# A change to a kernel

A Trainium2 kernel in raw Bass. Each change is traced through the code before it is run; then its result is given, and at the end why.

## The kernel

This version passes the check below. Parts that the changes do not touch are left out, as marked.

~~~python
import concourse.bass as bass
from concourse import mybir
from contextlib import ExitStack
P = 128
SG = 8
def network(nc, a, out, N, E):
    fp32, i32, bf16 = mybir.dt.float32, mybir.dt.int32, mybir.dt.bfloat16
    ALU, ACT = mybir.AluOpType, mybir.ActivationFunctionType
# ... lines 9 to 14 stand in the diff
    R3 = a["L3_gnn_W_r"].shape[0]
    NR = a["L3_gnn_rule_ids"].shape[0]
    TE = -(-E // P)
    TN = -(-N // P)
    SLOTS = -(-(TE + TN - 1) // (2 * SG)) * 2 * SG
    G = SLOTS // SG
    SC = -(-SLOTS // P)
    NT = TN + 1
    assert NT % 2 == 0 and SLOTS - (TE + TN - 1) <= 1 and G % 2 == 0
    M = NT // 2
    C = NT * D
    ELAST = E - (TE - 1) * P
    NLAST = N - (TN - 1) * P
    EPS = 1e-5
    ctx = ExitStack()
    with ctx:
        def sb(name, shape, dt=fp32):
            return ctx.enter_context(nc.sbuf_tensor(name, shape, dt))
# ... lines 33 to 42 left out
        table3_d = dram("table3", (NT * P, R3 * 2 * D))
        drel_d = dram("slot_node", (SLOTS, P), bf16)
        ea_slot_d = dram("edge_attr_by_slot", (SLOTS, P * ED))
        src_d = dram("tile_source", (SC * P, P))
        W = D + 1
        PIECES = (16, 16, 12, 8)
        FIRST = [sum(PIECES[:c]) for c in range(len(PIECES))]
        START = [SG * f for f in FIRST]
        ROWS_OF = [SG * n for n in PIECES]
        flat = sb("flat", [P, SLOTS * D])
        values = flat[:, 0:2 * P * W].rearrange("p (s d) -> p s d", d=W)
        taken = [0]
        def early(rows_, shape, dt=fp32):
            n = 1
            for k in shape:
# ... lines 58 to 64 stand in the diff
                return x
            names = "abcd"[:len(shape)]
            return x.rearrange(f"p ({' '.join(names)}) -> p {' '.join(names)}", **dict(zip(names, shape)))
        PLACES = 64
        got = early(P, [PLACES * W])
        ident = sb("ident", [P, P])
# ... lines 71 to 76 left out
        fill_i = early(1, [2 * P], i32)
        zero_i = early(1, [P], i32)
# ... lines 79 to 95 left out
        rule_ids = sb("rule_ids", [NR, 1], i32)
        rule_rows = sb("rule_rows", [NR, D])
        ruleT = sb("ruleT", [D, NR])
        key_rule = sb("key_rule", [P, NR])
        rel_sum = sb("rel_sum", [P, R3])
        rel_key = sb("rel_key", [P, R3, D])
        def row(name, t0=0, t1=NT):
            return rows[:, ROWS.index(name), :].unsqueeze(1).broadcast_to([P, t1 - t0, D])
        dst_rows = early(P, [SC, P], i32)
        reach_i = sb("reach_i", [P, SC], i32)
        reach = sb("reach", [P, SC])
        slot_t = sb("slot_t", [P, SC])
        slot_n = sb("slot_n", [P, SC])
# ... lines 109 to 121 stand in the diff
        xs = sb("xs", [P, NT, D])
        h = sb("h", [P, NT, D])
        uvT = sb("uvT", [P, 3 * C])
        u = uvT[:, 0:C].rearrange("p (t d) -> p t d", d=D)
        v = uvT[:, C:2 * C].rearrange("p (t d) -> p t d", d=D)
        hT = uvT[:, 2 * C:3 * C].rearrange("p (m k) -> p m k", k=P)
# ... lines 128 to 133 left out
        qn_room = sb("qn", [P, (NT - 1) * (D + NR) + P])
        qn = qn_room[:, 0:NT * (D + NR)].rearrange("p (t c) -> p t c", c=D + NR)
        h_parts = uvT[:, 0:3 * C // 2].bitcast(bf16).rearrange("p (a t d) -> p a t d", a=3, d=D)
        h_rest = uvT[:, 3 * C // 2:5 * C // 2].rearrange("p (t d) -> p t d", d=D)
        RING = 4
        TG = -(-TE // SG)
# ... lines 140 to 149 stand in the diff
        ea_room = early(P, [2 * SG * ED])
        ea = ea_room.rearrange("p (b k) -> p b k", b=2)
        tile_idx1 = ea_room[:, 0:TE].bitcast(i32)
# ... lines 153 to 159 stand in the diff
        base = sb("base", [P, SC * P])
        rule_e = sb("rule_e", [P, P, NR])
        pack = early(P, [SC, 4, P], i32)
        dprev = early(P, [SC, P], i32)
        dnext = early(P, [SC, P], i32)
        work = [early(P, [SC, P]) for _ in range(3)]
        drel_rows = early(P, [SC, P // 2]).bitcast(bf16)
        ps = ctx.enter_context(nc.psum_tensor("ps", [P, 4096], fp32))
        acc = ps[:, 0:2048]
        aux = ps[:, 2048:4096]
# ... lines 170 to 180 left out
        PICK, CH = 3, 5
        BINS, BIN = 2 * TN // CH, CH * PICK * P // 2
        assert TN % CH == 0 and src_oh_at + BINS * BIN <= taken[0] and 2 * PICK * P <= M * P
        src_oh = flat[:, src_oh_at:src_oh_at + BINS * BIN].bitcast(bf16).rearrange("p (q t k) -> p q t k", q=BINS, t=CH)
        src_row = uT.rearrange("p m k -> p (m k)")[:, 0:2 * PICK * P].rearrange("p (b k) -> p b k", b=2)
        top, fore, back = [sb(name, [P, P]) for name in ("top", "fore", "back")]
        carry_f = sb("carry_f", [1, P + 1])
        carry_b = sb("carry_b", [1, P + 1])
        carry_col = sb("carry_col", [P, 2])
        drop = sb("drop", [1, 1])
# ... lines 191 to 199 stand in the diff
        bqk = early(P, [NR])
        b23 = early(P, [D])
        mean_col = early(P, [1])
        pre = early(P, [NT, D])
        pre2 = early(P, [NT, D])
        src_rows = early(P, [SC, P])
        HALVES = ((0, 16), (16, NT))
        assert 8 < M <= 16 and M * P + 2 * NR * M <= 2048
        def pair(name):
            return paired[:, PAIRS.index(name), :]
        def part(x, t0, t1):
            return x[:, t0:t1, :]
        PITCH, SHIFT = 73, 3
# ... lines 213 to 218 stand in the diff
        assert KEPT + WIDE - W + ROWS_OF[LAST] * WIDE <= 2 * P * W
        padded = flat[:, KEPT + WIDE - W:KEPT + WIDE - W + ROWS_OF[LAST] * WIDE]
        padded_rows = padded.rearrange("p (s d) -> p s d", d=WIDE)
        def room_of(n):
            return SHIFT + PITCH * n - ASIDE * (n % 7 == 6)
        assert ASIDE <= WIDE - W and all(room_of(n) // 512 == (room_of(n) + WIDE - 1) // 512 for n in range(NT))
        qr_ps = [ps[:, 2048 + 1024 * k:2048 + 1024 * (k + 1)].rearrange("p (q s c) -> p q s c", q=2, s=4) for k in range(2)]
        assert QR <= P
# ... lines 227 to 229 left out
        def tiles(x):
            return x[:, 0:C].rearrange("p (t d) -> p t d", t=NT)
        S = {}
        def s(name):
            if name not in S:
                S[name] = sem(name)
            return S[name]
        for name in ("init", "const", "scratch", "x_in", "weights", "dst_in", "dve"):
            s(name)
        gat = [s(f"gathered{b}") for b in range(RING)]
        tile_gat = [s(f"tiles_gathered{b}") for b in range(TRING)]
# ... lines 241 to 245 left out
        NB = G // RING
        assert G % RING == 0
        def loaded(engine, row_, largest):
            _, values_ = nc.values_load_multi_w_load_instructions(
                row_, engines=[engine], min_val=0, max_val=largest,
                skip_runtime_bounds_check_because="counted on the chip from the destinations")
            return values_
        def slot_tiles(engine, g):
# ... lines 254 to 259 stand in the diff
        def picks_of(k):
# ... lines 261 to 268 stand in the diff
            for g in range(G):
                step(g, g % RING, G - g)
        def landed(eng, l, g, b):
            eng.wait_ge(gat[b], ((l - 2) * NB + 1) * PER + (g - b) * (PER // RING))
        BIG, FAR = 1e38, 2.0 ** 20
        def chunk(eng, c, step):
            for lg in range(PIECES[c]):
                step(FIRST[c] + lg, lg, lg % RING, PIECES[c] - lg)
        def summed(c, lg, left):
# ... lines 278 to 281 left out
            if c == 2:
                once = PIECES[c] - RING
# ... lines 284 to 313 left out
        for j, name in enumerate(ROWS):
# ... lines 315 to 319 left out
        def _(sp):
            full = (TE - 1) * P
            sp.dma_start(xs[:, 0:TN - 1, :], a["x"][0:(TN - 1) * P, :].rearrange("(t p) d -> p t d", p=P)).then_inc(s("x_in"), 16)
            sp.wait_ge(s("xs_clear"), 1)
            sp.dma_start(xs[0:NLAST, TN - 1, :], a["x"][(TN - 1) * P:N, :]).then_inc(s("x_in"), 16)
            sp.dma_start(dst_rows[:, 0:SC - 1, :], a["dst"][0:(SC - 1) * P * P].rearrange("(c p k) -> p c k", p=P, k=P)).then_inc(s("dst_in"), 16)
# ... lines 326 to 332 stand in the diff
                sp.dma_start(tile_pack[TE - 1 - (SC - 1) * P:TE - (SC - 1) * P, j, SC - 1, 0:ELAST], a[name][full:E].unsqueeze(0)).then_inc(s("tiles_in"), 16)
            dflat = dst_d.rearrange("t k -> (t k)")
            sp.dma_start(dflat[1:E + 1].rearrange("(p k) -> p k", k=E // 16), a["dst"].rearrange("(p k) -> p k", k=E // 16)).then_inc(s("scratch"), 16)
            for j, name in enumerate(("src", "dst", "edge_type_16", "edge_type_8")):
                sp.dma_start(pack_d[0:TE - 1, j * P:(j + 1) * P], a[name][0:full].rearrange("(t k) -> t k", k=P)).then_inc(s("scratch"), 16)
                sp.dma_start(pack_d[TE - 1:TE, j * P:j * P + ELAST], a[name][full:E].unsqueeze(0)).then_inc(s("scratch"), 16)
            for j, f in enumerate((zero_i, fill_i, zero_i, zero_i)):
                sp.dma_start(pack_d[TE - 1:TE, j * P + ELAST:(j + 1) * P], f[0:1, 0:P - ELAST]).then_inc(s("scratch"), 16)
            for q in range(2):
                sp.dma_start(w0[q * D:(q + 1) * D], a["L0_gnn_weight"].rearrange("r i o -> i r o")).then_inc(s("w0_in"), 16)
            def table_out(l, n, b, table):
                sp.wait_ge(s("tabA"), NT * l + n + 1)
                sp.wait_ge(s("tabB"), NT * l + n + 1)
                sp.dma_start(table[bass.ds(n * P, P), :], stage[:, b, :]).then_inc(tab[b], 16)
# ... lines 347 to 354 left out
            sp.dma_start(ea_d[E:TE * P, :].rearrange("n d -> (n d)").unsqueeze(0), zeros[0:1, :].unsqueeze(1).broadcast_to([1, (TE * P - E) * ED // 512, 512])).then_inc(s("ea_scratch"), 16)
            sp.wait_ge(s("work"), 1)
            for c in range(SC):
                sp.dma_start(drel_d[START[c]:START[c] + ROWS_OF[c], :], drel_rows[0:ROWS_OF[c], c, :]).then_inc(s("drel_out"), 16)
            sp.wait_ge(s("tile_work"), 1)
# ... lines 360 to 362 left out
            for c in range(SC):
                sp.wait_ge(s("ea_taken"), 16 * (c + 1))
                sp.dma_start(ea_slot_d[START[c]:START[c] + ROWS_OF[c], :], ea_rows[0:ROWS_OF[c], :]).then_inc(s("ea_slot_out"), 16)
            def plain_table(src_, table, signal, count):
                for k, (t0, t1) in enumerate(HALVES):
                    sp.wait_ge(s(signal), count + k)
                    sp.dma_start(table[t0 * P:t1 * P, :].rearrange("(t p) d -> p t d", p=P), part(src_, t0, t1)).then_inc(s("plain_table_out"), 16)
# ... lines 370 to 376 left out
            for q in range(2, PICKS):
                sp.wait_ge(s("src_oh"), TN // CH * (q - 1))
# ... lines 379 to 383 left out
            def drow_in(k, g, b):
                sp.wait_ge(s("ohT"), k * G + g + 1)
# ... lines 386 to 397 left out
            sp.dma_start(out[HALVES[1][0] * P:(TN - 1) * P, :].rearrange("(t p) d -> p t d", p=P), xs[:, HALVES[1][0]:TN - 1, :]).then_inc(s("stored"), 16)
            sp.dma_start(out[(TN - 1) * P:N, :], xs[0:NLAST, TN - 1, :]).then_inc(s("stored"), 16)
            sp.wait_ge(s("stored"), 48)
        @block.gpsimd
        def _(pool):
            nc.gpsimd.iota(iota_n[:], pattern=[[1, P]], base=0, channel_multiplier=0, allow_small_or_imprecise_dtypes=True).then_inc(s("const"), 1)
            nc.gpsimd.iota(iota_tile[:], pattern=[[P, SC]], base=0, channel_multiplier=1, allow_small_or_imprecise_dtypes=True).then_inc(s("const"), 1)
            for c in range(SC):
                nc.gpsimd.iota(iota_slot[:, c:c + 1], pattern=[[1, 1]], base=START[c], channel_multiplier=1, allow_small_or_imprecise_dtypes=True).then_inc(s("const"), 1)
            nc.gpsimd.iota(iota_p[:], pattern=[[1, 1]], base=0, channel_multiplier=1, allow_small_or_imprecise_dtypes=True).then_inc(s("const"), 1)
            nc.gpsimd.iota(iota_node[:], pattern=[[P, NT]], base=0, channel_multiplier=1, allow_small_or_imprecise_dtypes=True).then_inc(s("const"), 1)
            nc.gpsimd.memset(ident[:], 0.0).then_inc(s("ident0"), 1)
# ... lines 410 to 415 left out
            pool.dma_start(dflat[E + 1:(TE + 1) * P].unsqueeze(0), fill_i[0:1, 0:(TE + 1) * P - E - 1]).then_inc(s("scratch_fill"), 16)
# ... lines 417 to 420 left out
            for c in range(SC):
                n = min(P, SLOTS - START[c])
                at_ = bass.IndirectOffsetOnAxis(ap=slot_ti[0:n, c:c + 1], axis=0)
                nc.gpsimd.indirect_dma_start(pack[0:n, c, :, :].rearrange("p a k -> p (a k)"), None, pack_d[:, :], at_).then_inc(s("packed"), 16)
                nc.gpsimd.indirect_dma_start(dprev[0:n, c, :], None, dst_d[:, :], at_).then_inc(s("packed"), 16)
                nc.gpsimd.indirect_dma_start(dnext[0:n, c, :], None, dst_d[:, :], at_, element_offset=2).then_inc(s("packed"), 16)
            def gather(l, g, table, dest, idx):
                b = g % RING
                for j in range(SG):
                    at_ = bass.IndirectOffsetOnAxis(ap=idx[:, g * SG + j:g * SG + j + 1], axis=0)
                    nc.gpsimd.indirect_dma_start(dest[:, b, j, :], None, table, at_).then_inc(gat[b], 16)
            pool.wait_ge(s("tables_made"), 1)
# ... lines 433 to 439 stand in the diff
                if g >= TRING:
                    pool.wait_ge(s("used"), g - TRING + 3 + 3)
                gather_tiles(0, g, table0_d.rearrange("n (r d) -> (n r) d", d=D), lambda p: got0[:, p, 0:D], tile_idx0)
                if g in TAKE_EA:
# ... lines 444 to 447 left out
                    nc.gpsimd.indirect_dma_start(ea_rows[0:ROWS_OF[c], :], None, ea_d.rearrange("(t e) d -> t (e d)", e=P),
                                                 bass.IndirectOffsetOnAxis(ap=slot_ti[0:ROWS_OF[c], c:c + 1], axis=0)).then_inc(s("ea_taken"), 16)
            pool.wait_ge(s("weights"), NW)
            nc.gpsimd.indirect_dma_start(rule_rows[:], None, a["L3_gnn_rule_emb"][:, :],
                                         bass.IndirectOffsetOnAxis(ap=rule_ids[:, 0:1], axis=0)).then_inc(s("rule_rows"), 16)
            pool.wait_ge(s("plain_table_out"), 32)
            for g in range(TG):
                if g >= TRING:
                    pool.wait_ge(s("used"), G + g - TRING + 3 + 3)
                gather_tiles(1, g, table1_d[:, :], lambda p: got0[:, p, 0:D], tile_idx1)
            pool.wait_ge(s("plain_table_out"), 64)
            for g in range(G):
                if g >= RING:
                    pool.wait_ge(s("used"), 2 * G + g - RING + 3)
# ... lines 462 to 474 stand in the diff
            chain = [0]
            def link(ins):
                chain[0] += 1
                ins.then_inc(s("dve"), 1)
                dve.wait_ge(s("dve"), chain[0])
            V.memset(xs[:, TN - 1:NT, :], 0.0).then_inc(s("xs_clear"), 1)
# ... lines 481 to 485 left out
            V.memset(tile_pack[:, :, SC - 1, :], 0).then_inc(s("init"), 1)
            def stage_free(eng, l, n):
                before = l * len(range(n % 4, NT, 4)) + n // 4
                if before:
                    eng.wait_ge(tab[n % 4], 16 * before)
# ... lines 491 to 499 left out
            def deviation(between=None):
# ... lines 501 to 504 left out
                V.tensor_scalar(var[:], var[:], 1.0 / D, EPS, ALU.mult, ALU.add).then_inc(s("var"), 1)
# ... lines 506 to 512 left out
            def rectified():
                deviation()
                for t0, t1 in HALVES:
                    V.scalar_tensor_tensor(part(h, t0, t1), part(v, t0, t1), 0.0, each(std, t0, t1), ALU.max, ALU.mult).then_inc(s("h"), 1)
# ... lines 517 to 526 left out
            link(V.memset(pack[:, SC - 1, :, :], 0))
            dve.sem_inc(s("pack_clear"), 1)
            dve.wait_ge(s("reach_row"), 1)
            for c in range(SC):
                link(V.tensor_scalar(work[0][:, :, :].rearrange("p c k -> p (c k)"), aux[:, 1024:1024 + SC * P], iota_slot[:, c:c + 1], None, ALU.is_lt, ALU.add, accum_out=slot_t[:, c:c + 1]))
            link(V.tensor_copy(slot_ti[:], slot_t[:]))
            link(V.tensor_scalar(reach_i[:], slot_ti[:], PLACES - 1, None, ALU.bitwise_and))
            link(V.tensor_scalar(slot_place[:], reach_i[:], float(W), None, ALU.mult))
            link(V.tensor_tensor(slot_n[:], iota_slot[:], slot_t[:], ALU.subtract))
            V.tensor_scalar(slot_n128[:], slot_n[:], float(P), None, ALU.mult).then_inc(s("slot_t"), 1)
            for n in range(EARLY):
                table_half(n)
# ... lines 539 to 546 stand in the diff
            V.memset(zeros[:], 0.0).then_inc(s("init_w"), 1)
            V.memset(w1c[:], 0.0).then_inc(s("init_w"), 1)
            V.memset(paired, 0.0).then_inc(s("init_w"), 1)
            V.memset(wqk, 0.0).then_inc(s("init_w"), 1)
# ... lines 551 to 559 stand in the diff
            link(V.tensor_scalar(valid[:], work[2], 0.0, None, ALU.is_ge))
            link(V.tensor_scalar(seg_start[:], work[2], float(P - 1), None, ALU.is_le))
            link(V.tensor_tensor(valid[:], valid[:], seg_start[:], ALU.mult))
            for seg, other in ((seg_start, dprev), (seg_end, dnext)):
                link(V.tensor_tensor(seg[:], dst_, other, ALU.not_equal))
                link(V.tensor_tensor(seg[:], seg[:], valid[:], ALU.mult))
# ... lines 566 to 572 stand in the diff
            dve.sem_inc(s("tables_made"), 1)
            def segment_bounds():
                link(V.tensor_scalar(valid[:], valid[:], 2.0 * BIG, -BIG, ALU.mult, ALU.add))
                link(V.tensor_scalar(seg_start[:], seg_start[:], -BIG, None, ALU.mult))
                link(V.tensor_scalar(seg_end[:], seg_end[:], -BIG, None, ALU.mult))
                for c in range(SC):
                    V.tensor_tensor_scan(open_s[:, c, :], zeros[:, 0:P], seg_start[:, c, :], 0.0, ALU.add, ALU.min)
                    link(V.tensor_tensor_scan(open_e[:, c, ::-1], zeros[:, 0:P], seg_end[:, c, ::-1], 0.0, ALU.add, ALU.min))
                link(V.tensor_scalar(aside[:, 0:1], slot_n[:, LAST:SC], 6.0, float(ASIDE), ALU.is_equal, ALU.mult))
                for n in range(13, NT, 7):
                    link(V.tensor_scalar(drop_b[:], slot_n[:, LAST:SC], float(n), float(ASIDE), ALU.is_equal, ALU.mult))
                    link(V.tensor_tensor(aside[:, 0:1], aside[:, 0:1], drop_b[:], ALU.add))
# ... lines 585 to 596 stand in the diff
                link(V.tensor_scalar(low_b[:, 0], low_b[:, 0], FAR, None, ALU.add))
                for c in range(1, SC):
                    link(V.tensor_scalar(held[:, 0, c - 1, :], iota_node[:], low_b[:, 0, c:c + 1], carried[:, c:c + 1], ALU.is_equal, ALU.mult))
                link(V.tensor_scalar(held[:, 1], held[:, 0], -1.0, 1.0, ALU.mult, ALU.add))
                link(V.memset(carry_f[:], -BIG))
                link(V.memset(carry_b[:], -BIG))
            def onehots(g, b):
                for j in range(SG):
                    last = V.tensor_scalar(oh[:, b, j, :], iota_n[:], drel[:, bass.ds(g * SG + j, 1)], None, ALU.is_equal)
                last.then_inc(s("oh"), 1)
            def onehots_T(k, g, b):
                dve.wait_ge(drows[b], (k * G // 2 + 1) * 16 + (g - b) * 8)
                V.tensor_scalar(ohT[:, b], drow[:, b], iota_p[:, 0:1], None, ALU.is_equal).then_inc(s("ohT"), 1)
            def first_layer():
                for g in range(G):
                    dve.wait_ge(s("used"), g + 1)
                    onehots(g, g % 2)
            def sources(q, b):
                dve.wait_ge(srcs[b], 8 * (q - b) + 16)
                for c in range(TN // CH):
                    dve.wait_ge(s("src_used"), TN // CH * q + c + 1)
                    for k in range(CH):
                        last = V.tensor_scalar(src_oh[:, 5 * b + c, k, :], src_row[:, b], iota_node[:, CH * c + k:CH * c + k + 1], None, ALU.is_equal)
                    last.then_inc(s("src_oh"), 1)
            def picked(q, b):
                dve.wait_ge(s("src_used"), TN // CH * (q + 3))
                first = ((q + 1) * 2 * SG + 2 * SG - PICK) % PLACES
                V.tensor_reduce(got0[:, first:first + PICK, 0:D], picked_ps[b].rearrange("p k a d -> p k d a"), AX, ALU.add).then_inc(s("picked"), 1)
            def mean_layer():
                for i in range(G // 2):
# ... lines 627 to 629 left out
                    dve.wait_ge(s("used"), G + 2 * i + 1)
# ... lines 631 to 633 left out
                    dve.wait_ge(s("used"), G + 2 * i + 2)
# ... lines 635 to 640 left out
            dve.wait_ge(s("used"), 2 + G)
# ... lines 642 to 696 left out
            V.tensor_tensor(h_parts[:, 2], h_rest, h_parts[:, 1], ALU.subtract).then_inc(s("qn"), 1)
# ... lines 698 to 703 left out
            dve.wait_ge(s("used"), 2 + 2 * G)
            for t0, t1 in HALVES:
                V.tensor_tensor(part(u, t0, t1), part(tiles(acc), t0, t1), each(rcnt, t0, t1), ALU.mult).then_inc(s("u"), 1)
# ... lines 707 to 730 left out
            def before2(g, b):
                dve.wait_ge(s("eb_ps"), g + 1)
                onehots_T(0, g, b)
                dve.wait_ge(s("used"), 2 * G + g + 1)
# ... lines 735 to 744 left out
            dve.wait_ge(s("used"), 2 + 3 * G)
# ... lines 746 to 759 left out
            for n in range(NT):
                dve.wait_ge(s("node_mm"), 17 + (n >= HALVES[1][0]))
                stage_free(dve, 1, n)
                V.tensor_tensor(stage[:, n % 4, :].rearrange("p (r q d) -> p r q d", q=2, d=D)[:, :, 1, :],
                                aux[:, n * D:(n + 1) * D].unsqueeze(1).broadcast_to([P, R3, D]), rel_key[:], ALU.add).then_inc(s("tabA"), 1)
            for k, (t0, t1) in enumerate(HALVES):
                dve.wait_ge(s("node_mm"), 19 + k)
                V.tensor_tensor(qn[:, t0:t1, 0:D], part(tiles(aux), t0, t1), row("L3_gnn_Wq_bias", t0, t1), ALU.add).then_inc(s("qn"), 1)
            V.tensor_tensor(qn[:, :, D:QR], aux[:, M * P:M * P + NT * NR].rearrange("p (t r) -> p t r", r=NR),
                            bqk.unsqueeze(1).broadcast_to([P, NT, NR]), ALU.add).then_inc(s("qn"), 1)
            def before3(g, b):
# ... lines 771 to 782 stand in the diff
                dve.wait_ge(s("used"), 3 * G + w + 1)
                for j in range(SG):
                    last = V.tensor_scalar(oh[:, b % 2, j, :], iota_n[:], drel[:, bass.ds(w * SG + j, 1)], base[:, bass.ds(w * SG + j, 1)], ALU.is_equal, ALU.mult)
                last.then_inc(s("oh"), 1)
            def last_weights_of(k):
                w = FIRST[LAST] + k
                dve.wait_ge(s("used"), 3 * G + (w + 1 if k < 2 else FIRST[LAST] + 2 if k < 4 else w - 1))
                for j in range(SG):
                    last = V.tensor_scalar((oh, ohT)[k % 4 // 2][:, k % 2, j, :], iota_n[:], drel[:, bass.ds(w * SG + j, 1)], base[:, bass.ds(w * SG + j, 1)], ALU.is_equal, ALU.mult)
                last.then_inc(s("oh"), 1)
# ... lines 793 to 800 left out
            def mix(c):
# ... lines 802 to 826 left out
                V.tensor_scalar(prob[:, 0:n, :], prob[:, 0:n, :], 0.0, None, ALU.min).then_inc(s("exp_in"), 1)
# ... lines 828 to 831 left out
                if c:
# ... lines 833 to 835 left out
                    dve.wait_ge(s("used"), 2 + 3 * G + FIRST[c])
# ... lines 837 to 840 left out
            dve.sem_inc(s("scored"), 2)
            dve.sem_inc(s("prod"), 2)
# ... lines 843 to 848 left out
            dve.wait_ge(s("used"), 2 + 4 * G)
# ... lines 850 to 860 left out
        def _(act):
            A = nc.scalar
            roots, moved, squares = [0], [0], [0]
            def root():
                for t0, t1 in HALVES:
                    squares[0] += 1
                    act.wait_ge(s("centred"), squares[0])
                    A.activation(part(u, t0, t1), part(v, t0, t1), ACT.Square).then_inc(s("squared"), 1)
                roots[0] += 1
                act.wait_ge(s("var"), roots[0])
                A.activation(std[:], var[:], ACT.Sqrt).then_inc(s("std"), 1)
            def take_transposed(dest):
                for m in range(0, M, 4):
                    n = min(4, M - m)
                    act.wait_ge(s("T_ps"), moved[0] + 1)
                    A.copy(dest[:, m:m + n, :], tp[moved[0] % 2][:, 0:n * P].rearrange("p (m k) -> p m k", m=n)).then_inc(s("T_sb"), 1)
# ... lines 877 to 883 left out
            for n in range(NT):
# ... lines 885 to 888 left out
                if n >= EARLY:
                    act.wait_ge(s("tab_ps"), 2 * n + 1)
                    A.copy(stage[:, n % 4, 0:512], acc[:, at_:at_ + 512]).then_inc(s("tabA"), 1)
                act.wait_ge(s("tab_ps"), 2 * n + 2)
                A.copy(stage[:, n % 4, 512:1024], acc[:, at_ + 512:at_ + 1024]).then_inc(s("tabB"), 1)
# ... lines 894 to 896 left out
            for k, (t0, t1) in enumerate(HALVES):
                act.wait_ge(s("elu_in"), 1 + k)
                A.activation(part(v, t0, t1), part(v, t0, t1), ACT.Exp).then_inc(s("elu_exp"), 1)
            root()
            take_transposed(hT)
            def take_ea(g, b):
                act.wait_ge(s("eaT_ps"), g + 3)
                act.wait_ge(s("eb_ps"), g + 1)
                A.copy(eaT[:, b % 2], tp[b % 2][:, 0:2 * P].rearrange("p (q k) -> p q k", q=2)).then_inc(s("eaT_sb"), 1)
            def step2(g, b, left):
# ... lines 907 to 909 left out
                act.wait_ge(s("used"), 2 * G + g + 1)
                A.activation(msg[:, b % 2], got1[:, b], ACT.Silu).then_inc(s("silu"), 1)
# ... lines 912 to 914 left out
            act.wait_ge(s("used"), 2 + 3 * G)
            t0, t1 = HALVES[1]
            A.copy(part(u, t0, t1), part(tiles(acc), t0, t1)).then_inc(s("u_second"), 1)
            take_transposed(uT)
            for k, (t0, t1) in enumerate(HALVES):
                act.wait_ge(s("silu_in"), 1 + k)
                A.activation(part(u, t0, t1), part(v, t0, t1), ACT.Silu).then_inc(s("silu_out"), 1)
# ... lines 922 to 925 left out
            for n in range(NT):
                act.wait_ge(s("tab_ps"), 2 * NT + n + 1)
                stage_free(1, n)
                A.copy(stage[:, n % 4, :].rearrange("p (r q d) -> p r q d", q=2, d=D)[:, :, 0, :],
# ... lines 930 to 943 stand in the diff
                if c == LAST:
                    act.wait_ge(s("used"), 2 + 3 * G + FIRST[LAST - 1])
                    A.copy(flat[:, KEPT:KEPT + WIDE - W], zeros[:, 0:WIDE - W])
                    for lg in range(PIECES[LAST]):
                        A.copy(padded_rows[:, lg * SG:(lg + 1) * SG, W:WIDE], zeros[:, 0:SG * (WIDE - W)].rearrange("p (s d) -> p s d", s=SG))
                    A.activation(padded_rows[:, :, D:W], zeros[:, 0:ROWS_OF[LAST]].unsqueeze(2), ACT.Copy, bias=1.0).then_inc(s("padding"), 1)
                chunk(act, c, step3(c))
                act.wait_ge(s("exp_in"), c + 1)
                if c:
                    A.activation(drop[:], drop[:], ACT.Exp, scale=float(D) ** -0.5).then_inc(s("drop"), 1)
                A.activation(prob[:, 0:n, :], prob[:, 0:n, :], ACT.Exp, scale=float(D) ** -0.5).then_inc(s("exp_out"), 1)
            root()
        @block.tensor
        def _(pe):
            T = nc.tensor
# ... lines 959 to 963 left out
            pe.sem_inc(s("qr_ps"), 2)
            pe.sem_inc(s("src_used"), 2 * TN // CH)
            pe.wait_ge(s("const"), 9)
            pe.wait_ge(s("reach"), 1)
            for c in range(SC):
                last = T.matmul(aux[:, 1024 + c * P:1024 + (c + 1) * P], reach[:, c:c + 1].broadcast_to([P, P]), ident[:], start=True, stop=True)
            last.then_inc(s("reach_row"), 1)
            def node_transposes(src, *ready):
                for m in range(0, M, 4):
# ... lines 973 to 976 left out
                    for j in range(m, min(M, m + 4)):
                        last = T.transpose(tp[moved[0] % 2][:, (j - m) * P:(j - m + 1) * P], part(src, 2 * j, 2 * j + 2).rearrange("p t d -> p (t d)"), ident[:])
                    last.then_inc(s("T_ps"), 1)
                    moved[0] += 1
            def node_products(dest, lhs, w, more=None):
                for k, (t0, t1) in enumerate(HALVES):
                    pe.wait_ge(s("T_sb"), moved[0] - (2, 0)[k])
                    for m in range(t0 // 2, t1 // 2):
                        last = T.matmul(dest[:, m * P:(m + 1) * P], lhs[:, m, :], w, start=True, stop=True)
                        if more is not None:
                            last = T.matmul(dest[:, M * P + 2 * NR * m:M * P + 2 * NR * (m + 1)], lhs[:, m, :], more, start=True, stop=True)
                    last.then_inc(s("node_mm"), 1)
# ... lines 989 to 1006 left out
            def sum_into_nodes(b, n, rows_):
                for j in range(SG):
                    last = T.matmul(acc[:, bass.ds(n[j] * D, D)], oh[:, b, j, :], rows_[:, j, :], start=False, stop=True, skip_group_check=True)
                last.then_inc(s("used"), 1)
            def pick(q, b):
                pe.wait_ge(s("picked"), q + 1)
                for c in range(TN // CH):
                    pe.wait_ge(s("src_oh"), TN // CH * q + c + 1)
                    for k in range(CH):
                        t = CH * c + k
                        for j in range(PICK):
                            last = T.matmul(picked_ps[b][:, j], src_oh[:, 5 * b + c, k, j * P:(j + 1) * P], h_parts[:, :, t, :],
                                            start=(t == 0 and j % 2 == 0), stop=(t == TN - 1), skip_group_check=True)
                    last.then_inc(s("src_used"), 1)
            def gathered_sums(l):
                pitch, shift, width = ((PITCH, SHIFT, W), (D, 0, D))[l]
                def step(g, b, left):
# ... lines 1024 to 1026 left out
                    place = slot_places(PE_, g)
                    pe.wait_ge(s("oh"), l * G + g + 1)
# ... lines 1029 to 1032 left out
                    for j in range(SG):
                        last = T.matmul(acc[:, bass.ds(n[j] * pitch + shift, width)], oh[:, b % 2, j, :], got[:, bass.ds(place[j], width)],
                                        start=False, stop=True, skip_group_check=True)
                    last.then_inc(s("used"), 1)
# ... lines 1037 to 1043 left out
            for c in range(SC):
                T.transpose(aux[0:1, START[c]:START[c] + P], slot_n[:, c:c + 1], ident[:])
                last = T.transpose(aux[0:1, 512 + START[c]:512 + START[c] + P], slot_place[:, c:c + 1], ident[:])
            last.then_inc(s("rows_ps"), 1)
            for n in range(EARLY, LATE):
                table_ps(0, n)
            def rows_to_columns(j, rows_, first):
                for c in range(SC):
                    last = T.transpose(aux[:, 512 * j + first[c]:512 * j + first[c] + P], rows_[:, c, :], ident[:])
# ... lines 1053 to 1063 stand in the diff
            pe.wait_ge(s("tabB"), NT)
            pe.wait_ge(s("tables_made"), 1)
            rows_to_columns(0, work[0], START)
            clear_sums()
            pe.wait_ge(s("bounds"), 1)
# ... lines 1069 to 1074 stand in the diff
            pe.wait_ge(s("bounds"), 2)
            T.matmul(aux[:, 1536:1536 + 2 * SC], low_T[:].broadcast_to([2 * SC, P]), ident[0:2 * SC, 0:2 * SC], start=True, stop=True).then_inc(s("bounds_ps"), 1)
            gathered_sums(0)
            node_transposes(h[:], *both("h", 3))
# ... lines 1079 to 1081 left out
            for q, rows_ in enumerate((wl_rows, wr_rows)):
                T.transpose(aux[:, q * D:(q + 1) * D], rows_[:].rearrange("o q i -> o (q i)"), ident[0:D, 0:D])
            T.transpose(aux[0:D, 128:128 + P], w2, ident[:])
            T.transpose(aux[:, 256:256 + P], pair("wq"), ident[:])
            pe.wait_ge(s("rule_rows"), 16)
            T.matmul(aux[0:D, 1024:1024 + NR], rule_rows[:], ident[0:NR, 0:NR], start=True, stop=True)
            pe.wait_ge(s("rel_sum"), 1)
            for r in range(R3):
                last = T.matmul(aux[:, 512 + r * D:512 + (r + 1) * D], rel_sum[0:D, r:r + 1].broadcast_to([D, P]), wk2[:], start=True, stop=True)
            last.then_inc(s("prep_ps"), 1)
# ... lines 1092 to 1094 left out
            T.matmul(aux[:, 1664:1664 + NR], wk3[:].rearrange("p q d -> p (q d)"), ruleT[:], start=True, stop=True).then_inc(s("prep_ps"), 1)
            pe.wait_ge(s("prep"), 2)
            T.matmul(aux[:, 1024:1024 + NR], wqT, key_rule[:], start=True, stop=True)
            T.matmul(aux[:, 1024 + NR:1024 + 2 * NR], bq_col.broadcast_to([D, P]), key_rule[0:D, :], start=True, stop=True).then_inc(s("prep_ps"), 1)
            pe.wait_ge(s("prep"), 3)
            node_products(aux, hT, pair("wr"))
            pe.wait_ge(s("qn"), 1)
# ... lines 1102 to 1114 left out
            def ea_T(g, b):
                pe.wait_ge(eas[b % 2], 16 + (g - b % 2) * 8)
                for q in range(2):
                    last = T.transpose(tp[b % 2][:, q * P:(q + 1) * P], ea[:, b % 2, q * P:(q + 1) * P], ident[:])
                last.then_inc(s("eaT_ps"), 1)
            def edges2(g, b, n):
                pe.wait_ge(s("ohT"), g + 3)
                pe.wait_ge(s("eaT_sb"), g + 1)
                for q in range(2):
                    T.matmul(eb[b % 2][:, 256 * q:256 * q + 256], eaT[:, b % 2, q, :], w1c.rearrange("p s d -> p (s d)"), start=True, stop=False, skip_group_check=True)
                    for j in range(4 * q, 4 * q + 4):
                        last = T.matmul(eb[b % 2][:, j * D:(j + 1) * D], ohT[:, b % 2, j, :], v[:, bass.ds(n[j], 1), :].rearrange("p t d -> p (t d)"), start=False, stop=True, skip_group_check=True)
                last.then_inc(s("eb_ps"), 1)
            tiles_of = {0: slot_tiles(PE_, 0)}
            def step2(g, b, left):
# ... lines 1130 to 1138 left out
                pe.wait_ge(s("oh"), 2 * G + g + 1)
# ... lines 1140 to 1157 left out
            pe.wait_ge(s("qn"), 4)
            def query(g, b, n):
                pe.wait_ge(s("ohT"), G + g + 3)
                pe.wait_ge(s("prod"), g + 1)
                for j in range(SG):
                    last = T.matmul(qr_ps[g % 2][:, j // 4, j % 4], ohT[:, b % 2, j, :], qn_room[:, bass.ds(n[j] * QR, P)], start=True, stop=True)
                last.then_inc(s("qr_ps"), 1)
            def weigh(w, lw, b, n=None):
                n = n or slot_tiles(PE_, w)
                pe.wait_ge(s("oh"), 3 * G + w + 1)
                pe.wait_ge(s("values"), w + 1)
                for j in range(SG):
                    last = T.matmul(acc[:, bass.ds(n[j] * PITCH + SHIFT, W)], oh[:, b % 2, j, :], values[:, bass.ds(lw * SG + j, 1), :].rearrange("p s d -> p (s d)"),
                                    start=False, stop=True, skip_group_check=True)
                last.then_inc(s("used"), 1)
# ... lines 1173 to 1180 left out
            def mix(c):
                n = ROWS_OF[c]
                pe.wait_ge(s("scored"), 2 + FIRST[c] + PIECES[c])
                T.transpose(room[0][0:n, 0:P], base[:, START[c]:START[c] + n], ident[:]).then_inc(s("sm_ps"), 1)
                pe.wait_ge(s("sm"), 3 * c + 1)
                T.transpose(room[1][0:1, 0:n], fore[0:n, P - 1:P], ident[0:n, 0:n])
                T.transpose(room[2][0:1, 0:n], back[0:n, 0:1], ident[0:n, 0:n]).then_inc(s("sm_ps"), 1)
                pe.wait_ge(s("sm"), 3 * c + 2)
                T.matmul(room[3][0:n, 0:1], carry_f[0:1, 0:n], ident[0:1, 0:1], start=True, stop=True)
                T.matmul(room[3][0:n, 1:2], carry_b[0:1, 1:n + 1], ident[0:1, 0:1], start=True, stop=True).then_inc(s("sm_ps"), 1)
                pe.wait_ge(s("sm"), 3 * c + 3)
                T.transpose(room[0][:, 0:n], top[0:n, :], ident[0:n, 0:n]).then_inc(s("sm_ps"), 1)
                if c:
                    pe.wait_ge(s("drop"), c)
                    T.matmul(room[1][:, 0:1], drop[:].broadcast_to([1, P]), ident[0:1, 0:1], start=True, stop=True).then_inc(s("drop_ps"), 1)
# ... lines 1196 to 1201 left out
            for k in range(PIECES[LAST]):
# ... lines 1203 to 1205 left out
                pe.wait_ge(s("oh"), 3 * G + w + 1)
                pe.wait_ge(s("values"), w + 1)
                for j in range(SG):
                    last = T.matmul(acc[:, bass.ds(at_[j], WIDE)], (oh, ohT)[k % 4 // 2][:, k % 2, j, :],
                                    flat[:, bass.ds(from_left[j] + (KEPT + WIDE - W - ASIDE + (k * SG + j) * WIDE), WIDE)],
                                    start=False, stop=True, skip_group_check=True)
                last.then_inc(s("used"), 1)
# ... lines 1213 to 1216 left out
def kernel(**inputs):
# ... lines 1218 to 1223 left out
    N, E = arrays["x"].shape[0], arrays["src"].shape[0]
# ... lines 1225 to 1227 left out
~~~

## The check

Each version is built for the chip and then run in the instruction-level simulator with its race detector on. The run must end, and the outputs must be finite and agree with the reference within bounds. A version can fail by a data race, a semaphore race, a deadlock, NaN or inf, wrong values, a read of memory that it has not written, or a refusal by the build. The simulator fills memory that was never written with NaN and refuses most reads of bytes that still belong to an earlier tile.

## Change 1, to the kernel above

~~~diff
--- before.py
+++ after.py
@@ -9,6 +9,7 @@
     AX = mybir.AxisListType.X
     PE_ = mybir.EngineType.PE
     SP_ = mybir.EngineType.SP
+    DVE_, ACT_ = mybir.EngineType.DVE, mybir.EngineType.Activation
     D = a["x"].shape[1]
     ED = a["edge_attr_32"].shape[1]
     R0 = a["L0_gnn_weight"].shape[0]
@@ -58,7 +59,7 @@
                 n *= k
             x = flat[0:rows_, taken[0]:taken[0] + n]
             taken[0] += n
-            assert taken[0] <= SLOTS * (D - 2)
+            assert taken[0] <= SLOTS * (D - 3)
             if dt != fp32:
                 x = x.bitcast(dt)
             if len(shape) == 1:
@@ -109,13 +110,13 @@
         slot_n128 = sb("slot_n128", [P, SC])
         slot_ti = sb("slot_ti", [P, SC], i32)
         slot_place = sb("slot_place", [P, SC])
-        slot_row = flat[0:1, SLOTS * (D - 2):SLOTS * D].bitcast(i32).rearrange("o (g k j) -> o g k j", k=2, j=SG)
+        slot_row = flat[0:1, SLOTS * (D - 3):SLOTS * D].bitcast(i32).rearrange("o (g k j) -> o g k j", k=3, j=SG)
         slot_aside = sb("slot_aside", [1, 2, PIECES[-1], SG], i32)
         aside = sb("aside", [P, 2])
         drel = sb("drel", [P, SLOTS])
         tile_idx0 = early(P, [TE], i32)
         idx1 = early(P, [SLOTS], i32)
-        idx3 = sb("idx3", [P, SLOTS], i32)
+        tile_idx3 = sb("tile_idx3", [P, TE], i32)
         seg_start = sb("seg_start", [P, SC, P])
         seg_end = sb("seg_end", [P, SC, P])
         valid = sb("valid", [P, SC, P])
@@ -140,10 +141,9 @@
         TRING = PLACES // SG
         got0 = got.rearrange("p (t d) -> p t d", d=W)
         got1 = got[:, 0:RING * SG * D].rearrange("p (b s d) -> p b s d", b=RING, s=SG)
-        assert TRING * SG >= TN + 4 * SG and PLACES * W >= 4 * SC * P and TE <= SC * P
-        tile_pack = got[:, 0:2 * SC * P].bitcast(i32).rearrange("p (a c k) -> p a c k", a=2, c=SC)
-        tile_work = got[:, 2 * SC * P:4 * SC * P].rearrange("p (a c k) -> p a c k", a=2, c=SC)
-        got3 = uvT[:, 0:RING * SG * 2 * D].rearrange("p (b s d) -> p b s d", b=RING, s=SG)
+        assert TRING * SG >= TN + 4 * SG and PLACES * W >= 6 * SC * P and TE <= SC * P
+        tile_pack = got[:, 0:3 * SC * P].bitcast(i32).rearrange("p (a c k) -> p a c k", a=3, c=SC)
+        tile_work = got[:, 3 * SC * P:6 * SC * P].rearrange("p (a c k) -> p a c k", a=3, c=SC)
         oh = sb("oh", [P, 2, SG, P])
         drow = sb("drow", [P, 2, SG, P], bf16)
         ohT = sb("ohT", [P, 2, SG, P])
@@ -153,7 +153,6 @@
         src_oh_at = taken[0]
         eaT = early(P, [2, 2, P])
         msg = sb("msg", [P, 2, SG, D])
-        prod = msg[:, 0].rearrange("p (q s) d -> p q s d", q=2)
         stage = early(P, [4, R0 * D])
         ea_rows = stage.rearrange("p b k -> p (b k)")
         assert P * ED == 4 * R0 * D
@@ -191,9 +190,10 @@
         drop_b = sb("drop_b", [P, 1])
         rescale = sb("rescale", [P, NT])
         den = sb("den", [P, NT])
-        prob = flat[:, 2 * P * W:2 * P * W + P * NR].rearrange("p (s r) -> p s r", r=NR)
-        prob_m = flat[:, 2 * P * W + P * NR:2 * P * W + 2 * P * NR].rearrange("p (s r) -> p s r", r=NR)
-        assert 2 * P * W + 2 * P * NR <= SLOTS * (D - 2)
+        prob = uvT[:, 0:P * NR].rearrange("p (s r) -> p s r", r=NR)
+        prob_m = uvT[:, P * NR:2 * P * NR].rearrange("p (s r) -> p s r", r=NR)
+        RING3 = 2 * P * W
+        assert RING3 + PLACES * 2 * D <= SLOTS * (D - 3) and 2 * P * NR <= C
         PAIRS = ("wk1", "w1a", "w1b", "w3a", "wq", "wl", "wr", "w23", "w4", "centre")
         paired = early(P, [len(PAIRS), P])
         wqk = early(P, [2 * NR])
@@ -213,6 +213,7 @@
         assert all((SHIFT + PITCH * n) // 512 == (SHIFT + PITCH * n + W - 1) // 512 for n in range(NT)) and SHIFT + PITCH * NT <= 2048
         mixed = acc[:, SHIFT:SHIFT + PITCH * NT].rearrange("p (t d) -> p t d", d=PITCH)
         QR = D + NR
+        AT3 = 1536 + 4 * SC
         WIDE, ASIDE = 127, 56
         LAST = SC - 1
         KEPT = (PIECES[LAST - 1] * SG) * W
@@ -254,6 +255,8 @@
             return loaded(engine, slot_row[0:1, g, 0, :], NT - 1)
         def slot_places(engine, g):
             return loaded(engine, slot_row[0:1, g, 1, :], (PLACES - 1) * W)
+        def slot_places3(engine, g):
+            return loaded(engine, slot_row[0:1, g, 2, :], (PLACES - 1) * 2 * D)
         def tiles_in(k):
             return min(SG, TE - k * SG)
         PICKS = 22
@@ -261,8 +264,10 @@
             return PICK if k % 2 and 1 <= k // 2 <= PICKS else 0
         def tiles_landed(eng, l, k):
             b = k % TRING
-            of_layer = sum(tiles_in(q) for q in range(b, TG, TRING))
-            eng.wait_ge(tile_gat[b], 16 * (l * of_layer + sum(tiles_in(q) - l * picks_of(q) for q in range(b, k + 1, TRING))))
+            def gathered_in(n, q):
+                return tiles_in(q) - (picks_of(q) if n == 1 else 0)
+            of_layers = sum(gathered_in(n, q) for n in range(l) for q in range(b, TG, TRING))
+            eng.wait_ge(tile_gat[b], 16 * (of_layers + sum(gathered_in(l, q) for q in range(b, k + 1, TRING))))
         EARLY = 6
         TAKE_EA = (12, 22, 32, 42)
         def groups(eng, step):
@@ -326,7 +331,7 @@
             sp.wait_ge(s("init"), INIT)
             sp.dma_start(dst_rows[0:TE - 1 - (SC - 1) * P, SC - 1, :],
                          a["dst"][(SC - 1) * P * P:full].rearrange("(p k) -> p k", k=P)).then_inc(s("dst_in"), 16)
-            for j, name in enumerate(("src", "edge_type_16")):
+            for j, name in enumerate(("src", "edge_type_16", "edge_type_8")):
                 sp.dma_start(tile_pack[:, j, 0:SC - 1, :], a[name][0:(SC - 1) * P * P].rearrange("(c p k) -> p c k", p=P, k=P)).then_inc(s("tiles_in"), 16)
                 sp.dma_start(tile_pack[0:TE - 1 - (SC - 1) * P, j, SC - 1, :],
                              a[name][(SC - 1) * P * P:full].rearrange("(p k) -> p k", k=P)).then_inc(s("tiles_in"), 16)
@@ -433,7 +438,7 @@
             for b in range(4):
                 pool.wait_ge(tab[b], 16 * len(range(b, NT, 4)))
             def gather_tiles(l, k, table, dest, idx):
-                for t in range(k * SG, k * SG + tiles_in(k) - l * picks_of(k)):
+                for t in range(k * SG, k * SG + tiles_in(k) - (picks_of(k) if l == 1 else 0)):
                     at_ = bass.IndirectOffsetOnAxis(ap=idx[:, t:t + 1], axis=0)
                     nc.gpsimd.indirect_dma_start(dest(t % PLACES), None, table, at_).then_inc(tile_gat[k % TRING], 16)
             for g in range(TG):
@@ -462,13 +467,15 @@
                 gather(2, g, table2_d[:, :], got1, idx1)
             for b in range(4):
                 pool.wait_ge(tab[b], 32 * len(range(b, NT, 4)))
-            for g in range(G):
-                if g == RING - 1:
+            got3 = flat[:, RING3:RING3 + PLACES * 2 * D].rearrange("p (t d) -> p t d", d=2 * D)
+            for k in range(TG):
+                if k == 3:
                     pool.wait_ge(s("node_mm"), 20)
-                if g >= RING:
-                    pool.wait_ge(s("scored"), g - RING + 3)
-                    pool.wait_ge(s("values"), g - RING + 1)
-                gather(3, g, table3_d.rearrange("n (r d) -> (n r) d", d=2 * D), got3, idx3)
+                    pool.wait_ge(s("qn"), 4)
+                if k >= TRING:
+                    pool.wait_ge(s("scored"), k - TRING + 3 + 3)
+                    pool.wait_ge(s("values"), k - TRING + 3 + 1)
+                gather_tiles(2, k, table3_d.rearrange("n (r d) -> (n r) d", d=2 * D), lambda p: got3[:, p, :], tile_idx3)
         @block.vector
         def _(dve):
             V = nc.vector
@@ -539,8 +546,9 @@
             dve.wait_ge(s("rows_ps"), 1)
             for k in range(2):
                 V.tensor_copy(slot_row[:, :, k, :], aux[0:1, 512 * k:512 * k + SLOTS].rearrange("o (g j) -> o g j", j=SG)).then_inc(s("n_row"), 1)
-            dve.wait_ge(s("tiles_in"), 16 * 6)
+            dve.wait_ge(s("tiles_in"), 16 * 9)
             link(V.scalar_tensor_tensor(tile_work[:, 0], tile_pack[:, 0], float(R0), tile_pack[:, 1], ALU.mult, ALU.add))
+            link(V.scalar_tensor_tensor(tile_work[:, 2], tile_pack[:, 0], float(R3), tile_pack[:, 2], ALU.mult, ALU.add))
             link(V.tensor_copy(src_rows, tile_pack[:, 0]))
             V.tensor_copy(tile_work[:, 1], tile_pack[:, 0]).then_inc(s("tile_work"), 1)
             V.memset(qn_room[:, NT * QR:], 0.0)
@@ -551,9 +559,8 @@
             V.memset(base[:, SLOTS:], 0.0)
             dve.wait_ge(s("packed"), 16 * 3 * SC)
             dve.wait_ge(s("slot_t"), 1)
-            src_, dst_, _, t8 = (pack[:, :, j, :] for j in range(4))
+            src_, dst_ = (pack[:, :, j, :] for j in range(2))
             link(V.tensor_copy(work[0], src_))
-            link(V.scalar_tensor_tensor(work[1], src_, float(R3), t8, ALU.mult, ALU.add))
             for c in range(SC):
                 link(V.tensor_scalar(work[2][:, c, :], dst_[:, c, :], slot_n128[:, c:c + 1], None, ALU.subtract))
             V.tensor_copy(drel_rows, work[2]).then_inc(s("work"), 1)
@@ -566,7 +573,7 @@
             for e, seg in enumerate((valid, seg_start)):
                 link(V.scalar_tensor_tensor(masked, seg[:], -FAR, dst_, ALU.mult, ALU.add))
                 link(V.tensor_reduce(lows[:, e * SC:(e + 1) * SC], masked, AX, ALU.min))
-            for j, (t, n) in enumerate(((tile_idx0, TE), (tile_idx1, TE), (drel[:], SLOTS), (idx3[:], SLOTS))):
+            for j, (t, n) in enumerate(((tile_idx0, TE), (tile_idx1, TE), (tile_idx3[:], TE), (drel[:], SLOTS))):
                 dve.wait_ge(s("work_T"), j + 1)
                 link(V.tensor_copy(t, aux[:, 512 * j:512 * j + n]))
             link(V.memset(got0[:, :, D:W], 1.0))
@@ -585,12 +592,14 @@
                 link(V.tensor_scalar(aside[:, 1:2], slot_n[:, LAST:SC], float(PITCH), float(SHIFT), ALU.mult, ALU.add))
                 link(V.tensor_tensor(aside[:, 1:2], aside[:, 1:2], aside[:, 0:1], ALU.subtract))
                 link(V.tensor_scalar(aside[:, 0:1], aside[:, 0:1], -1.0, float(ASIDE), ALU.mult, ALU.add))
+                link(V.tensor_scalar(slot_place[:], reach_i[:], float(2 * D), None, ALU.mult))
                 dve.sem_inc(s("bounds"), 1)
                 dve.wait_ge(s("bounds_ps"), 1)
                 V.tensor_reduce(low_T[:], aux[0:2 * SC, 1024:1024 + P], AX, ALU.min).then_inc(s("bounds"), 1)
                 link(V.tensor_copy(row_open[:].rearrange("o e c k -> o (e c k)"), aux[0:1, 0:2 * SC * P]))
                 for e in range(2):
                     link(V.tensor_copy(slot_aside[:, e], aux[0:1, 1280 + P * e:1280 + P * e + ROWS_OF[LAST]].rearrange("o (g j) -> o g j", j=SG)))
+                link(V.tensor_copy(slot_row[:, :, 2, :], aux[0:1, AT3:AT3 + SLOTS].rearrange("o (g j) -> o g j", j=SG)))
                 dve.wait_ge(s("bounds_ps"), 2)
                 link(V.tensor_copy(low_b[:].rearrange("p e c -> p (e c)"), aux[:, 1536:1536 + 2 * SC]))
                 link(V.tensor_tensor(carried[:], low_b[:, 0], low_b[:, 1], ALU.is_lt))
@@ -771,12 +780,16 @@
                 dve.wait_ge(s("qr_ps"), g + 1)
                 onehots_T(1, g, b)
             def score(g, lg, b):
-                landed(dve, 3, g, b)
+                place = slot_places3(DVE_, g)
+                if g < TG:
+                    tiles_landed(dve, 2, g)
                 dve.wait_ge(s("scored"), g + 2)
                 dve.wait_ge(s("qr_ps"), g + 3)
                 both_halves = "p (q s) d -> p q s d"
                 V.tensor_copy(rule_e[:, lg * SG:(lg + 1) * SG, :].rearrange(both_halves, q=2), qr_ps[g % 2][:, :, :, D:QR])
-                V.tensor_tensor(prod, qr_ps[g % 2][:, :, :, 0:D], got3[:, b, :, D:2 * D].rearrange(both_halves, q=2), ALU.mult).then_inc(s("prod"), 1)
+                for j in range(SG):
+                    last = V.tensor_tensor(msg[:, 0, j, :], qr_ps[g % 2][:, j // 4, j % 4, 0:D], flat[:, bass.ds(place[j] + (RING3 + D), D)], ALU.mult)
+                last.then_inc(s("prod"), 1)
                 dve.wait_ge(s("prod"), g + 3)
                 V.tensor_reduce(base[:, g * SG:(g + 1) * SG], msg[:, 0], AX, ALU.add).then_inc(s("scored"), 1)
             def weights_of(w, b):
@@ -930,14 +943,18 @@
                        acc[:, (n % 4) * 512:(n % 4) * 512 + 512].rearrange("p (r d) -> p r d", d=D)).then_inc(s("tabB"), 1)
             def step3(c):
                 def step(g, lg, b, left):
-                    landed(act, 3, g, b)
+                    place = slot_places3(ACT_, g)
+                    if g < TG:
+                        tiles_landed(act, 2, g)
                     if c == 2:
                         act.wait_ge(s("used"), 3 * G + g - 2 * PIECES[0] + 3)
                     if c == LAST:
                         to = padded_rows[:, lg * SG:(lg + 1) * SG, 0:D]
                     else:
                         to = values[:, START[c] % (2 * P) + lg * SG:START[c] % (2 * P) + (lg + 1) * SG, 0:D]
-                    A.copy(to, got3[:, b, :, 0:D]).then_inc(s("values"), 1)
+                    for j in range(SG):
+                        last = A.copy(to[:, j, :], flat[:, bass.ds(place[j] + RING3, D)])
+                    last.then_inc(s("values"), 1)
                 return step
             for c in range(SC):
                 n = ROWS_OF[c]
@@ -1053,11 +1070,10 @@
                 last.then_inc(s("work_T"), 1)
             pe.wait_ge(s("n_row"), 2)
             pe.wait_ge(s("tile_work"), 1)
-            for j in range(2):
+            for j in range(3):
                 rows_to_columns(j, tile_work[:, j], [c * P for c in range(SC)])
             pe.wait_ge(s("work"), 1)
-            for j, rows_ in ((2, work[2]), (3, work[1])):
-                rows_to_columns(j, rows_, START)
+            rows_to_columns(3, work[2], START)
             for n in range(LATE, NT):
                 table_ps(0, n)
             pe.wait_ge(s("tabA"), NT)
@@ -1069,6 +1085,8 @@
             for e, (t, k) in enumerate(((open_s, P - 1), (open_e, 0))):
                 for c in range(SC):
                     T.transpose(aux[0:1, (e * SC + c) * P:(e * SC + c + 1) * P], t[:, c, k:k + 1], ident[:])
+            for c in range(SC):
+                T.transpose(aux[0:1, AT3 + START[c]:AT3 + START[c] + P], slot_place[:, c:c + 1], ident[:])
             for e in range(2):
                 T.transpose(aux[0:1, 1280 + P * e:1280 + P * (e + 1)], aside[:, e:e + 1], ident[:])
             T.transpose(aux[0:2 * SC, 1024:1024 + P], lows[:], ident[:]).then_inc(s("bounds_ps"), 1)
~~~

### Trace

1. The diff, in order.
 - Engine names DVE_ and ACT_ are added.
 - The `early` limit falls to `SLOTS * (D - 3)`, and `slot_row` gets a third plane (k=3).
 - `idx3` gives way to `tile_idx3` [P, TE].
 - `tile_pack` and `tile_work` grow to three planes. The old `got3` in uvT goes, as does the view `prod`.
 - `prob` and `prob_m` move to uvT, and RING3 and AT3 are added.
 - `slot_places3` is added; `tiles_landed` and `gather_tiles` take l=2.
 - SP loads edge_type_8 into the tile pack.
 - Pool gathers layer 3 by tiles into flat[RING3:].
 - DVE builds tile_work[2], drops work[1], and copies four index tables in a new order.
 - `segment_bounds` rewrites slot_place and copies aux at AT3 into slot_row plane 2.
 - `score` and `step3` read flat at register offsets.
 - PE transposes three tile rows and, later, slot_place into aux[0, AT3..].

2. Sizes. PIECES sum to 52 groups, so G=52, SLOTS=416, SC=4, START=(0,128,256,352). `(TN % CH == 0)`, even NT and SHIFT+PITCH*NT<=2048 fit TN=25, NT=26, M=13. D=64 fits W=65, WIDE=127 and ASIDE=56. TE is 391 or 392, so TG=49. slot_row spans 3*416=1248 words, which is G*3*8, from 25376 to 26624.

3. Does the new ring overlap the values or slot_row? RING3=16640 and 64 places of 128 words end at 24832, below 25376. Values end at 16640. The three regions are disjoint.

4. The tile pack: 6*SC*P=3072 <= 4160. The memset of `tile_pack[:, :, SC-1, :]` covers all three planes. Nine DMAs give tiles_in 144, and the wait is 16*9. tile_work[2] is written with `link` before the tile_work increment that PE waits on. This closes.

5. The index tables: PE produces work_T 1,2,3 from tile_work planes in banks 0,1,2 of aux, then work_T 4 from work[2] in bank 3. DVE reads tile_idx0, tile_idx1, tile_idx3, drel at the same j. The order matches.

6. The landing counts. For l=1 the old formula gave the full layer 0 plus the layer 1 prefix minus picks; the new one gives the same. For l=2 the sum takes layer 0 in full, layer 1 less picks, and the prefix of layer 2 in full. `gather_tiles` subtracts picks only for l==1. With b=0, k=0 the total is exactly what Pool has issued. Groups 49..51 have no own tiles and follow the cumulative waits up to 48.

7. Place reuse. Tile group k overwrites the places of k-8. Its last tile can be used by a slot up to 24 later, 8(k-8)+31, in group k-5. `scored` starts at 2, so group k-5 done is k-2; the code waits k-8+6=k-2. `values` must be k-4; the code waits k-8+4. At k=8: scored 6, values 4, groups 0..3. At k=48: scored 46, values 44. Both agree, and the values lag is looser than the old one, so no new cycle shows.

8. Do early gathers hit early buffers still in use? k=0..2 write flat 16640..19712 after all table3 stores; k==3 then waits for node_mm 20 and qn 4. `paired` is early: the printed allocations place it at about 15847 plus what the omitted lines allocate. If that start is below 19712, the Wq product may read weights under overwrite. The allocations in lines 79 to 95 and 128 to 133 are left out, so this stays open and unproved.

9. `prob` in uvT: 2*P*NR <= C keeps it in the u part. The old got3 ring already overwrote uvT in layer 3, and the final u is written after used 2+4G. NR is not printed; the assertion would refuse NR above 6, and nothing printed fixes it.

10. Operands in `score`: qr_ps slice [P,D] from PSUM, flat slice [P,D] from SBUF, output msg[:,0,j,:]. One PSUM input only, which the Trainium skill (PSUM page) permits. The last of eight carries the increment, and the VectorE queue is strict FIFO. ACT's eight copies are alike. Plane 2 of slot_row is written long before both loads.

11. slot_place is rewritten from reach_i times 128. Its earlier PE read finished before rows_ps 1, which DVE waited for. The `link` precedes `sem_inc(s("bounds"), 1)`, and PE transposes after bounds 1. Largest value 63*128=8064, exact.

12. Where does AT3 lie? AT3=1536+16=1552 and the last transpose ends at 1552+352+128=2032. So the row is in aux 1536..2047, one PSUM bank. The other user of that bank is `T.matmul(aux[:, 1536:1536 + 2 * SC], low_T[:]...)`, columns 1536..1543. Bytes are disjoint, so values survive: a start flag clears bits and not data.

13. Is the read of that row ordered with this matmul? DVE: wait bounds_ps 1; `V.tensor_reduce(low_T[:]...)` increments bounds to 2; copy aux 0:1024; two copies from 1280..; then `slot_row[:, :, 2, :]` from aux[0, 1552:1968]; only then `dve.wait_ge(s("bounds_ps"), 2)`. PE: `pe.wait_ge(s("bounds"), 2)`, then the matmul, all 128 partitions. Bounds reaches 2 at the reduce, before the new copy. PE waits for nothing that follows the copy, and the copy waits for nothing that follows the matmul.

14. Did the old neighbours share the bank? The old reads after bounds 2 were in 0..1023 and 1280..1535, banks 0, 1 and 2 of aux; the matmul is in bank 3. The new copy alone enters the matmul's bank, in partition 0, quadrant 0. The Trainium skill's PSUM page calls two engines on one bank and quadrant at once a collision even at disjoint columns, and asks for a semaphore guard by bank.

15. Could timing hide it? The 1024-element copy probably keeps the two apart in time, so a check of actual overlap might stay silent; a check of ordering finds the pair on every schedule. The chance of passing rests on this.

16. Forecast: the firmest fault is the unordered PE write and DVE read in aux bank 3 during segment_bounds, ahead of layer 3. The possible overwrite of early weights in step 8 is of the same class and comes later. Counts, indices and values otherwise agree.

Verdict before the run: it fails with a data race (chance of passing: 24 in 100).

### Result

The version failed with a data race.

~~~text
PsumBankConflict: PSUM bank conflict (core 0): DVE READ(ps) and the earlier PE WRITE(ps) both use PSUM bank 7, partitions 0-31, and nothing orders them: the earlier instruction is PE instruction #117 and engine DVE is only synchronized with PE instructions through #116.
Prior Instruction I-18136 :  PE Matmult wait:S[bounds]>=2 out=[dt.float32@ps_set+3584:[[4096, 128], [1, 8]]] in=[dt.float32@ident_set:[[128, 8], [1, 8]], dt.float32@low_T_set:[[1, 8], [0, 128]]] start_tensor_calc=True stop_tensor_calc=True tile_size=(32, 128) tile_position=(0, 0)  update:S[bounds_ps]++1
Current Instruction I-5736 : DVE TensorCopy wait:S[dve]>=63 out=[dt.int32@flat_set+25392:[[26624, 1], [24, 52], [1, 8]]] in=[dt.float32@ps_set+3600:[[4096, 1], [1, 416]]]  update:S[dve]++1
~~~

## Trying a fix

Steps 13 and 14 found this fault. The message's `ps_set+3584` write is the `low_T` matmul after `bounds` 2; its `ps_set+3600` read of 416 words is the `slot_row` plane 2 copy, in bank 7. The read can be made to finish before the increment that releases the matmul.

~~~diff
--- before.py
+++ after.py
@@ -596,9 +596,9 @@
                 dve.sem_inc(s("bounds"), 1)
                 dve.wait_ge(s("bounds_ps"), 1)
+                link(V.tensor_copy(slot_row[:, :, 2, :], aux[0:1, AT3:AT3 + SLOTS].rearrange("o (g j) -> o g j", j=SG)))
                 V.tensor_reduce(low_T[:], aux[0:2 * SC, 1024:1024 + P], AX, ALU.min).then_inc(s("bounds"), 1)
                 link(V.tensor_copy(row_open[:].rearrange("o e c k -> o (e c k)"), aux[0:1, 0:2 * SC * P]))
                 for e in range(2):
                     link(V.tensor_copy(slot_aside[:, e], aux[0:1, 1280 + P * e:1280 + P * e + ROWS_OF[LAST]].rearrange("o (g j) -> o g j", j=SG)))
-                link(V.tensor_copy(slot_row[:, :, 2, :], aux[0:1, AT3:AT3 + SLOTS].rearrange("o (g j) -> o g j", j=SG)))
                 dve.wait_ge(s("bounds_ps"), 2)
                 link(V.tensor_copy(low_b[:].rearrange("p e c -> p (e c)"), aux[:, 1536:1536 + 2 * SC]))
~~~

The copy still follows `bounds_ps` 1, which comes after the AT3 transposes. Its `link` completes before the reduce raises `bounds` to 2, so the PE write to bank 7 is ordered after the read. The number of `dve` increments is unchanged, and the copy needs nothing from the matmul, so no cycle arises. The risk is a later fault now uncovered, chiefly layer 3 gathers of groups 0 to 2 over early weights, left open in step 8. Chance of passing: 72 in 100.

The patched version passed the check.

The check passed, which bears out the missing order as the fault; the patched version was not run on a chip. The patch cures it: the copy completes before `bounds` reaches 2. It holds the `low_T` reduce and its matmul back until that copy has finished, and keeps the whole change. Placing the copy behind the wait for `bounds_ps` 2 should order the pair as well. The open doubt about the early weights stays unproven.

## Why change 1 failed

The Trainium skill's PSUM page gives the rule: two engines on one bank and quadrant need ordering even at disjoint columns. Before the change, DVE's reads between its reduce and its second `bounds_ps` wait stayed in other banks, and the read into `low_b` followed that wait. On a chip an actual overlap would raise PSUM_COLLISION and can return wrong data. The three copies in front probably separate the two in time, but nothing guarantees it.

The trace in hindsight. The forecast was right, and by the reported cause. Step 13 decided it, with steps 12 and 14 supplying the bank.

Step 14 is loose: the older read into `low_b` also touches the matmul's bank after `bounds` 2, so the new copy is not alone there. It is alone in standing before the second `bounds_ps` wait. Step 12 is loose too when it calls that matmul the other user of the bank: `rows_to_columns(3, work[2], START)` writes there as well, but DVE reads that result into `drel` before it raises `tables_made`, for which PE waits ahead of the later transposes.

Step 8 rested on left-out allocations and stayed a doubt. The patched version keeps those gathers unchanged and the check reported no race there; with the allocations left out, the printed code does not show why. Step 9 left NR open; the failing version reached the simulator, so the printed assertion `2 * P * NR <= C` held and NR is at most 6. Step 15 doubted whether a pair apart in time would be reported; the message shows that missing order is enough.

To carry over. When a change parks new data in unused columns of a PSUM bank, check every other engine's access to that bank and quadrant. The new access must either finish before the signal that releases the other engine's access, or stand after a wait that covers that access, even if the columns are disjoint.
